# A change to a kernel

A Trainium2 kernel in raw Bass for eight cores. Each change is traced through the code before it is run; then its result is given, and at the end why.

## The inputs

From the reference program:

~~~python
kernel_name = 'mk_seq_postln_d1_jaxref_1024_168f1f'
def setup_inputs(seed: int = 0):
    np.random.seed(seed)
    _w = jnp.asarray
    def _L0_attn_setup():
        import jax, jax.numpy as jnp
        import numpy as np
        EMBED_DIM = 1024
        NUM_HEADS = 16
        HEAD_DIM = EMBED_DIM // NUM_HEADS
        def _kernel_exp(x):
            return jnp.exp(x - jnp.max(x, axis=-1, keepdims=True))
        key = jax.random.key(seed)
        ks = jax.random.split(key, 9)
        s = 1.0 / np.sqrt(EMBED_DIM)
        inp = {'x': jax.random.normal(ks[0], (4, 8192, EMBED_DIM), dtype=jnp.float32)}
        for i, name in enumerate(['q', 'k', 'v', 'o']):
            inp[f'W{name}'] = jax.random.uniform(ks[1 + 2 * i], (EMBED_DIM, EMBED_DIM), jnp.float32, -s, s)
            inp[f'b{name}'] = jax.random.uniform(ks[2 + 2 * i], (EMBED_DIM,), jnp.float32, -s, s)
        return inp
    _L0_attn_in = _L0_attn_setup()
    def _L0_ffn_setup():
        import jax, jax.numpy as jnp
        import numpy as np
        EPS = 1e-05
        def _quantize(W):
            gamma = jnp.mean(jnp.abs(W))
            return jnp.clip(jnp.round(W / (gamma + EPS)), -1.0, 1.0)
        key = jax.random.key(seed)
        k_x, k_w1, k_b1, k_w2, k_b2 = jax.random.split(key, 5)
        n_embd = 1024
        d_ff = 4 * n_embd
        B, S = (4, 4096)
        bound1 = 1.0 / np.sqrt(n_embd)
        bound2 = 1.0 / np.sqrt(d_ff)
        x = jax.random.normal(k_x, (B, S, n_embd), dtype=jnp.float32)
        W1 = jax.random.uniform(k_w1, (d_ff, n_embd), jnp.float32, -bound1, bound1)
        b1 = jax.random.uniform(k_b1, (d_ff,), jnp.float32, -bound1, bound1)
        W2 = jax.random.uniform(k_w2, (n_embd, d_ff), jnp.float32, -bound2, bound2)
        b2 = jax.random.uniform(k_b2, (n_embd,), jnp.float32, -bound2, bound2)
        return {'x': x, 'W1': W1, 'b1': b1, 'W2': W2, 'b2': b2}
    _L0_ffn_in = _L0_ffn_setup()
    _d = {
        "L0_attn_x": _L0_attn_in["x"],
        "L0_attn_Wq": _L0_attn_in["Wq"],
        "L0_attn_bq": _L0_attn_in["bq"],
        "L0_attn_Wk": _L0_attn_in["Wk"],
        "L0_attn_bk": _L0_attn_in["bk"],
        "L0_attn_Wv": _L0_attn_in["Wv"],
        "L0_attn_bv": _L0_attn_in["bv"],
        "L0_attn_Wo": _L0_attn_in["Wo"],
        "L0_attn_bo": _L0_attn_in["bo"],
        "L0_ffn_W1": _L0_ffn_in["W1"],
        "L0_ffn_b1": _L0_ffn_in["b1"],
        "L0_ffn_W2": _L0_ffn_in["W2"],
        "L0_ffn_b2": _L0_ffn_in["b2"],
    }
    _x0 = _d["L0_attn_x"]
    _d["L0_attn_x"] = jax.random.normal(jax.random.fold_in(jax.random.key(seed), 1), (16, 2048, 1024), dtype=_x0.dtype)
    del _x0
    return _d
~~~

## The kernel

This version passes the check below. Parts that the changes do not touch are left out, as marked.

~~~python
import numpy as np
import concourse.bass as bass
import concourse.mybir as mybir
from concourse.bass_utils import run_bass_kernel_spmd
# ... lines 5 to 12 stand in the diff
NCORES = 8
NSEQ = 2
S = 2048
D = 1024
H = 16
# ... lines 18 to 24 left out
NJ = 16
NPAIR = NG * NJ
NU = 16
EPS_LN = 1e-5
EPS_Q = 1e-5
EPS_DEN = 1e-6
# ... lines 31 to 39 stand in the diff
AT_WO = AT_M0 + 32768
AT_REST = AT_WO + 32768
SB_END = 212864
# ... lines 43 to 64 left out
    for P in range(NPAIR):
# ... lines 66 to 73 left out
def build_program():
    nc = bass.Bass("TRN2", target_bir_lowering=False)
    xfm = nc.dram_tensor("xfm", [NSEQ, NP, 128, S], F32, kind="ExternalInput").ap()
    xtm = nc.dram_tensor("xtm", [NSEQ, NT, 128, D], F32, kind="ExternalInput").ap()
    wqT = nc.dram_tensor("wqT", [NP, 128, D], F32, kind="ExternalInput").ap()
    wkT = nc.dram_tensor("wkT", [NP, 128, D], F32, kind="ExternalInput").ap()
    wvT = nc.dram_tensor("wvT", [NP, 128, D], F32, kind="ExternalInput").ap()
    woT = nc.dram_tensor("woT", [NP, 128, D], F32, kind="ExternalInput").ap()
    w1r = nc.dram_tensor("w1r", [F4C, 128, NP, 128], F32, kind="ExternalInput").ap()
    w2r = nc.dram_tensor("w2r", [F4C, 128, D], F32, kind="ExternalInput").ap()
    bqd = nc.dram_tensor("bqd", [D], F32, kind="ExternalInput").ap()
    bkd = nc.dram_tensor("bkd", [D], F32, kind="ExternalInput").ap()
    bvd = nc.dram_tensor("bvd", [D], F32, kind="ExternalInput").ap()
    bod = nc.dram_tensor("bod", [D], F32, kind="ExternalInput").ap()
    b1d = nc.dram_tensor("b1d", [128, F4C], F32, kind="ExternalInput").ap()
    b2d = nc.dram_tensor("b2d", [D], F32, kind="ExternalInput").ap()
    out = nc.dram_tensor("out", [NSEQ, NT, 128, D], F32, kind="ExternalOutput").ap()
    w1t = nc.dram_tensor("w1t", [NJ, 128, 7, 512], F8, kind="Internal").ap()
    w2t = nc.dram_tensor("w2t", [7, 128, NJ, 512], F8, kind="Internal").ap()
    x1td = nc.dram_tensor("x1td", [NG, 128, NP, 512], F32, kind="Internal").ap()
# ... lines 94 to 100 stand in the diff
            g = nc.sbuf_tensor(f"pad{at}_{specs[0][0]}", [128, at // 4], F32)
            g.__enter__()
            open_.append(g)
        size = at
        for name, shape, dt in specs:
# ... lines 106 to 108 left out
            size += -(-int(np.prod(shape[1:])) * {F32: 4, BF16: 2, F16: 2, F8: 1}[dt] // 32) * 32
        assert size <= end, (specs[0][0], size, end)
        for g in reversed(open_):
            g.__exit__(None, None, None)
        return got
    def two(m, name):
# ... lines 115 to 123 stand in the diff
              [(f"xgl{i}", [128, NP, 128], BF16) for i in range(4)])
    xg = [m[f"xg{i}"] for i in range(4)]
    xgl = [m[f"xgl{i}"] for i in range(4)]
# ... lines 127 to 133 left out
    m = stack(AT_REST, SB_END, [("wv_h", [128, NP, D], BF16), ("wv_l", [128, NP, D], BF16),
                                ("wrc0", [128, D], F32), ("wrc1", [128, D], F32),
                                ("bk_r", [128, D], F32), ("bv_r", [128, D], F32),
                                ("kkern0", [128, D], F32), ("kkern1", [128, D], F32),
# ... lines 138 to 144 stand in the diff
    m = stack(AT_M0, AT_WO, [("m0_h", [128, NP, D], BF16), ("m0_l", [128, NP, D], BF16)])
    mh, ml = [m["m0_h"], wo_h], [m["m0_l"], wo_l]
    m = stack(AT_REST, SB_END, [("bq_r", [128, D], F32), ("ksrep", [128, D], F32),
# ... lines 148 to 158 left out
                                ("nma0", [128, H], F32), ("nma1", [128, H], F32),
                                ("den0", [128, H], F32), ("den1", [128, H], F32),
# ... lines 161 to 164 left out
    m = stack(AT_WQ, AT_M0, [("xq0", [128, 4, 256], F32), ("xq1", [128, 4, 256], F32),
# ... lines 166 to 173 left out
    boph, bopl, s1p, u2p = [m["boph0"]], [m["bopl0"]], two(m, "s1p"), two(m, "u2p")
    m = stack(AT_M0, AT_REST, [("w1s", [128, NJ, 7, 4, 128], F8),
                               ("u3p0", [128, 256], F32), ("u3p1", [128, 256], F32)])
    w1s, u3p = m["w1s"], two(m, "u3p")
# ... lines 178 to 181 left out
    st11, st12, st21, st22 = (two(m, f"st{q}") for q in (11, 12, 21, 22))
# ... lines 183 to 204 left out
    ra, rb, lA12, lS4 = two(m, "ra"), two(m, "rb"), m["lA12"], m["lS4"]
# ... lines 206 to 209 left out
    lA22, s1u, u2u, u3u = m["lA22"], two(m, "s1u"), two(m, "u2u"), two(m, "u3u")
# ... lines 211 to 219 left out
    PB = [ps(f"p{i}") for i in range(8)]
    p0, p1, p2, p3, p4, p5, p6, p7 = PB
    mbank = (p2, p3, p4, p5)
    def mk(name):
        g = nc.semaphore(name)
        h = g.__enter__()
        held.append(g)
        return h
    def mks(name, n):
        return [mk(f"{name}{i}") for i in range(n)]
    d_bk, d_bv, d_b1, d_bq, d_bo, d_b2 = (mk(f"d_{n}") for n in ("bk", "bv", "b1", "bq", "bo", "b2"))
    d_xg, d_wrc, d_wsl, d_wsp, d_xt = mks("d_xg", 4), mks("d_wrc", 2), mks("d_wsl", 2), mks("d_wsp", 2), mks("d_xt", 2)
    d_gam, d_gamb, d_kso, d_ksr = mk("d_gam"), mk("d_gamb"), mk("d_kso"), mk("d_ksr")
    d_w1t, d_x1t, d_x1b = mk("d_w1t"), mks("d_x1t", 2), mks("d_x1b", 2)
    d_w1, d_xq, d_vsl, d_vst = mks("d_w1", 4), mks("d_xq", 4), mks("d_vsl", 2), mks("d_vst", 2)
    d_h11, d_h12, d_h21, d_h22 = mks("d_h11", 2), mks("d_h12", 2), mks("d_h21", 2), mks("d_h22", 2)
    d_w2, d_a11, d_a21, d_a12 = mks("d_w2", 4), mk("d_a11"), mk("d_a21"), mk("d_a12")
    d_a22, d_ra, d_rb = mks("d_a22", 2), mks("d_ra", 2), mks("d_rb", 2)
    d_oa, d_ob = mks("d_oa", 2), mks("d_ob", 2)
    g_con, g_kvz = mk("g_con"), mk("g_kvz")
    t_k, t_v, t_kv, t_gam, t_kst = mk("t_k"), mk("t_v"), mk("t_kv"), mk("t_gam"), mk("t_kst")
    t_q, t_kvt, t_m, t_qtr, t_o, t_x1 = mk("t_q"), mk("t_kvt"), mk("t_m"), mk("t_qtr"), mk("t_o"), mk("t_x1")
    t_p, t_u = mk("t_p"), mk("t_u")
    s_wkh, s_sph, s_kexp = mk("s_wkh"), mk("s_sph"), mk("s_kexp")
    s_kvt, s_mh, s_qexp, s_qTh, s_x1T, s_ln1 = (mk(f"s_{n}") for n in ("kvt", "mh", "qexp", "qTh", "x1T", "ln1"))
# ... lines 245 to 251 stand in the diff
    v_xtb, v_o, v_ln1, v_x1b = mk("v_xtb"), mk("v_o"), mk("v_ln1"), mk("v_x1b")
    v_db1, v_xt, v_xo, v_v2 = mk("v_db1"), mk("v_xt"), mk("v_xo"), mk("v_v2")
    v_u2, v_u3, v_c22, v_c21, v_c12 = mk("v_u2"), mk("v_u3"), mk("v_c22"), mk("v_c21"), mk("v_c12")
    v_lA11, v_lS2, v_lS3, v_lS1, v_lA22, v_lA12, v_lS4 = (
        mk(f"v_{n}") for n in ("lA11", "lS2", "lS3", "lS1", "lA22", "lA12", "lS4"))
    v_S1, v_S2, v_S3, v_S4 = mk("v_S1"), mk("v_S2"), mk("v_S3"), mk("v_S4")
    v_uu2, v_uu3, v_ln2 = mk("v_uu2"), mk("v_uu3"), mk("v_ln2")
    v_res = mk("v_res")
    v_c = mk("v_c")
# ... lines 261 to 272 left out
    def slab_free(u):
# ... lines 274 to 276 left out
        kind, k = uses[b][n - 1]
# ... lines 278 to 290 left out
    def load_slab(e, kind, k, src):
# ... lines 292 to 295 left out
        e.dma_start(out=wsl[b][:], in_=src).then_inc(slab_full((kind, k))[0], 16)
    def sync_program(e):
# ... lines 298 to 326 left out
        def load_rest(u):
# ... lines 328 to 331 left out
            e.dma_start(out=rb[u % 2][:], in_=x1bd[tb, :, :]).then_inc(d_rb[u % 2], 16)
            e.dma_start(out=ra[u % 2][:], in_=x1bd[ta, :, :]).then_inc(d_ra[u % 2], 16)
        e.dma_start(out=bk_r[:], in_=bkd[None, :].broadcast_to([128, D])).then_inc(d_bk, 16)
        e.dma_start(out=bv_r[:], in_=bvd[None, :].broadcast_to([128, D])).then_inc(d_bv, 16)
        e.dma_start(out=b1_c[:], in_=b1d[:, :]).then_inc(d_b1, 16)
# ... lines 337 to 341 left out
        for t in range(NTT):
            if t + 1 < NTT:
                load_x(e, t + 1)
            if t < NT:
# ... lines 346 to 353 stand in the diff
                for q in (2 * (t - NT), 2 * (t - NT) + 1):
                    load_slab(e, "q", q, slab_src(t - NT + NJ * (q % 2)))
        for n in range(3):
# ... lines 357 to 359 left out
        e.wait_ge(v_qc, 4 * NJ)
# ... lines 361 to 384 left out
        for P in range(NPAIR):
# ... lines 386 to 435 left out
    def tensor_program(e):
# ... lines 437 to 449 left out
        def kv(t):
# ... lines 451 to 455 left out
            for pr in range(8):
                off = (pr % 3) * 129
                last = e.matmul(PB[4 + pr // 3][:, off:off + 129],
# ... lines 459 to 461 left out
                                stop=(i == NT - 1 and (pr % 3 == 2 or pr == 7)))
            last.then_inc(t_kv, 1)
        def boundary(si):
            e.wait_ge(v_kvev, 3 * si + 3)
            e.wait_ge(v_gfin, 3)
            e.transpose(p7[0:8, 0:128], kvacc[si][:].rearrange("p (a b) -> p a b", b=129)[:, :, 128],
                        ident[:]).then_inc(t_kst, 1)
        def kv_transposed(si):
            e.wait_ge(g_kvz, 16 * (si + 1))
            if si == 0:
# ... lines 472 to 474 left out
            for rr in range(2):
                for k in range(4):
                    pr = 4 * rr + k
                    last = e.transpose((p6, p7)[rr][:, k * 128:(k + 1) * 128],
                                       kvacc[si][:, pr * 129:pr * 129 + 128], ident[:])
# ... lines 480 to 536 left out
        def ffn1(P):
            g, j = divmod(P, NJ)
            banks = PB[4 * (P % 2):4 * (P % 2) + 4]
            for i in range(7):
                bank = banks[B1_BANK[i]]
                if i == 0:
# ... lines 543 to 548 left out
                    else:
                        e.wait_ge(s_h11, P - 1)
                elif i == 1 and P >= 2:
                    e.wait_ge(v_c21, P - 1)
                elif i == 2:
# ... lines 554 to 559 left out
                    else:
                        e.wait_ge(v_u3, P - 1)
                elif i == 3:
                    if P == 2:
                        e.wait_ge(s_x1T, 2 * NTT)
                    elif P >= 3:
                        e.wait_ge(v_c12, P - 1)
                elif i == 4:
                    e.wait_ge(s_s1, P + 1)
                elif i == 5:
                    e.wait_ge(v_u2, P + 1)
                elif i == 6:
                    e.wait_ge(v_c22, P + 1)
# ... lines 573 to 581 left out
        def ffn2(u):
# ... lines 583 to 585 left out
            for i in range(7):
# ... lines 587 to 592 left out
                if i == 0:
                    if u < 2:
                        e.wait_ge(s_h11, NPAIR - 1 + u)
                    else:
                        e.wait_ge(v_c, 4 * (u - 2) + 3)
                elif i == 1:
                    if u < 2:
                        e.wait_ge(v_c21, NPAIR - 1 + u)
                    else:
                        e.wait_ge(v_c, 4 * (u - 2) + 2)
                elif i == 2:
                    if u < 2:
                        e.wait_ge(v_u3, NPAIR - 1 + u)
                    else:
                        e.wait_ge(v_uu3, u - 1)
                elif i == 3:
                    if u < 2:
                        e.wait_ge(v_c12, NPAIR - 1 + u)
# ... lines 611 to 623 left out
        for t in range(NTT):
# ... lines 625 to 631 left out
            if t % NT:
                kv(t - 1)
            if t == NT - 1:
# ... lines 635 to 640 stand in the diff
            if t == NTT - 1:
                kv(t)
        for n in range(NTT + 2):
# ... lines 644 to 664 left out
        for P in range(NPAIR):
            if P == 2:
                e.wait_ge(v_u3, 1)
                e.wait_ge(v_c12, 1)
# ... lines 669 to 672 left out
    def scalar_program(e):
        def split_hi(k):
# ... lines 675 to 677 left out
            e.activation(wh[:, c, :], wsl[b][:], AF.Identity).then_inc(s_sph, 1)
        def kv_hi(si):
# ... lines 680 to 683 left out
            for rr in range(2):
                e.wait_ge(t_kvt, 2 * si + rr + 1)
                e.activation(kvTh[:, 4 * rr:4 * rr + 4, :].rearrange("p a b -> p (a b)"), (p6, p7)[rr][:, :],
                             AF.Identity).then_inc(s_kvt, 1)
        def m_hi(si):
            for k in range(16):
                pr, hf = divmod(k, 2)
                e.wait_ge(t_m, 16 * si + k + 1)
                e.activation(mh[si][:, pr, hf * 512:hf * 512 + 512], mbank[k % 4][:, :], AF.Identity).then_inc(s_mh, 1)
# ... lines 693 to 695 left out
        def q_hi(n):
            for rr in range(2):
# ... lines 698 to 700 left out
                e.activation(qTh[n % 2][:, 4 * rr:4 * rr + 4, :].rearrange("p a b -> p (a b)"), (p4, p5)[rr][:, :],
                             AF.Identity).then_inc(s_qTh, 1)
        def x1_turned(n):
            banks = (p2, p3) if n == NTT - 1 else (p6, p7)
            for rr in range(2):
# ... lines 706 to 708 left out
                e.activation(x1T[n % 2][:, 4 * rr:4 * rr + 4, :].rearrange("p a b -> p (a b)"), banks[rr][:, :],
                             AF.Identity).then_inc(s_x1T, 1)
        def ln1_sum(n):
            b = n % 2
            e.wait_ge(v_o, 2 * n + 2)
            e.activation(junk[:], x1[b][:], AF.Identity, accum_out=lnt[:, b:b + 1]).then_inc(s_ln1, 1)
        def ln1_rest(n):
# ... lines 716 to 722 left out
            e.activation(lnt[:, 8 + b:9 + b], lnt[:, 6 + b:7 + b], AF.Ln, bias=epsc[:, 0:1]).then_inc(s_ln1, 1)
            e.wait_ge(s_ln1, 6 * n + 3)
            e.activation(lnt[:, 10 + b:11 + b], lnt[:, 8 + b:9 + b], AF.Exp, scale=-0.5).then_inc(s_ln1, 1)
            e.wait_ge(s_ln1, 6 * n + 4)
            e.activation(lnt[:, 12 + b:13 + b], lnt[:, 2 + b:3 + b], AF.Identity,
                         scale=lnt[:, 10 + b:11 + b]).then_inc(s_ln1, 1)
            e.wait_ge(s_ln1, 6 * n + 5)
            e.activation(x1[b][:], x1[b][:], AF.Identity, bias=lnt[:, 12 + b:13 + b],
                         scale=lnt[:, 10 + b:11 + b]).then_inc(s_ln1, 1)
        def x_operand_hi(g, i):
# ... lines 733 to 747 left out
            e.activation(boph[g % 2][:, i, :, :], src[:], AF.Identity).then_inc(s_xo, 1)
        def f1_start(P):
            b = P % 2
# ... lines 751 to 757 stand in the diff
            bt, jj = divmod(P, 4)
            e.wait_ge(t_p, 7 * P + 5)
# ... lines 760 to 768 stand in the diff
            e.wait_ge(v_c21, P + 1)
            e.activation(st21[bt % 2][:, :, jj, :], st21[bt % 2][:, :, jj, :], AF.Relu,
                         bias=db1[:, j:j + 1]).then_inc(s_h21, 1)
        def ln2_sums(u):
            b = u % 2
            e.wait_ge(v_c, 4 * u + 2)
            e.activation(junk2[:], rb[b][:], AF.Identity, accum_out=lnt2[:, 1:2]).then_inc(s_ln2, 1)
            e.wait_ge(v_c, 4 * u + 4)
            e.wait_ge(s_ln2, 8 * u + 1)
            e.activation(junk2[:], ra[b][:], AF.Identity, accum_out=lnt2[:, 0:1]).then_inc(s_ln2, 1)
        def ln2_rest(u):
            b = u % 2
            e.wait_ge(v_ln2, 4 * u + 2)
            e.activation(junk2[:], rb[b][:], AF.Square, scale=LN2_SQ, bias=lnt2[:, 5:6],
                         accum_out=lnt2[:, 7:8]).then_inc(s_ln2, 1)
            e.wait_ge(s_ln2, 8 * u + 3)
            e.activation(junk2[:], ra[b][:], AF.Square, scale=LN2_SQ, bias=lnt2[:, 4:5],
# ... lines 786 to 789 left out
            e.activation(lnt2[:, 10:12], lnt2[:, 8:10], AF.Exp, scale=-0.5).then_inc(s_ln2, 1)
            e.wait_ge(v_ln2, 4 * u + 4)
            e.activation(rb[b][:], rb[b][:], AF.Identity, bias=lnt2[:, 13:14], scale=lnt2[:, 11:12]).then_inc(s_ln2, 1)
            e.activation(ra[b][:], ra[b][:], AF.Identity, bias=lnt2[:, 12:13], scale=lnt2[:, 10:11]).then_inc(s_ln2, 1)
        for c in range(NP):
            e.wait_ge(d_wrc[c % 2], 16 * (c // 2 + 1))
            e.activation(wk_h[:, c, :], wrc[c % 2][:], AF.Identity).then_inc(s_wkh, 1)
# ... lines 797 to 827 left out
        for P in range(NPAIR):
# ... lines 829 to 837 left out
        for u in range(NU):
# ... lines 839 to 844 left out
            e.activation(s1u[b][:], PB[4 * b][:, :], AF.Identity).then_inc(s_us1, 1)
# ... lines 846 to 849 left out
    def vector_program(e):
# ... lines 851 to 854 left out
        def x_lo(n):
            e.wait_ge(d_xg[n % 4], 16 * (n // 4 + 1))
            e.tensor_tensor(xgl[n % 4][:], xg[n % 4][:], xgh[n % 4], op=OP.subtract).then_inc(v_xl, 1)
        def split_lo(k):
# ... lines 859 to 861 left out
            e.scalar_tensor_tensor(wl[:, c, :], wsl[b][:], 1.0, wh[:, c, :],
                                   op0=OP.mult, op1=OP.subtract).then_inc(v_spl, 1)
        def gamma_slab(g):
            e.wait_ge(*slab_full(("gam", g)))
            e.tensor_reduce(absps[:, g:g + 1], wsl[g % 2][:], axis=AX.X, op=OP.add,
                            apply_absolute_value=True).then_inc(v_gam, 1)
        def gamma_end():
            e.wait_ge(v_gam, NSLAB)
            e.tensor_reduce(absps[:, 64:65], absps[:, 0:32], axis=AX.X, op=OP.add).then_inc(v_gfin, 1)
# ... lines 871 to 883 stand in the diff
                e.wait_ge(*slab_full(("q", q)))
                if q == 0:
                    e.wait_ge(v_thr, 4)
                else:
                    e.wait_ge(v_qt, q)
                e.tensor_scalar(scr0[:], wsl[r][:], thr[:, 1:2], None, op0=OP.is_lt,
                                saturate=False).then_inc(v_qlt, 1)
                e.wait_ge(v_qlt, q + 1)
# ... lines 892 to 895 left out
                e.scalar_tensor_tensor(dst, wsl[r][:].rearrange("p (a b) -> p a b", a=2), thr[:, 0:1],
                                       scr0[:].rearrange("p (a b) -> p a b", a=2),
                                       op0=OP.is_gt, op1=OP.subtract, saturate=False).then_inc(v_qt, 1)
            e.wait_ge(v_qt, 2 * j + 2)
            e.tensor_tensor(qout[:, W1_S1, :], qout[:, W1_A21, :], qout[:, W1_A22, :], op=OP.add,
                            saturate=False).then_inc(v_qc, 1)
            e.tensor_tensor(qout[:, W1_S3, :], qout[:, W1_A11, :], qout[:, W1_A21, :], op=OP.subtract,
                            saturate=False).then_inc(v_qc, 1)
            e.wait_ge(v_qc, 4 * j + 1)
            e.tensor_tensor(qout[:, W1_S2, :], qout[:, W1_S1, :], qout[:, W1_A11, :], op=OP.subtract,
                            saturate=False).then_inc(v_qc, 1)
            e.wait_ge(v_qc, 4 * j + 3)
            e.tensor_tensor(qout[:, W1_S4, :], qout[:, W1_A12, :], qout[:, W1_S2, :], op=OP.subtract,
                            saturate=False).then_inc(v_qc, 1)
        def quant_w2(k):
# ... lines 911 to 919 left out
            elif step in (1, 3):
# ... lines 921 to 924 left out
                e.scalar_tensor_tensor(dst, vsl[r][:].rearrange("p (a b) -> p a b", a=2), thr[:, 2:3],
                                       vscr[:].rearrange("p (a b) -> p a b", a=2),
                                       op0=OP.is_gt, op1=OP.subtract, saturate=False).then_inc(v_v2, 1)
# ... lines 928 to 932 left out
        def boundary(si):
# ... lines 934 to 941 left out
            e.tensor_copy(ksrow[:, :], p7[0:8, 0:128]).then_inc(v_ksr, 1)
        def kv_lo(si):
            for rr in range(2):
                e.wait_ge(s_kvt, 2 * si + rr + 1)
                e.scalar_tensor_tensor(kvTl[:, 4 * rr:4 * rr + 4, :].rearrange("p a b -> p (a b)"),
                                       (p6, p7)[rr][:, :], 1.0,
                                       kvTh[:, 4 * rr:4 * rr + 4, :].rearrange("p a b -> p (a b)"),
                                       op0=OP.mult, op1=OP.subtract).then_inc(v_kvt, 1)
        def m_lo(si):
            for k in range(16):
# ... lines 952 to 954 left out
                e.scalar_tensor_tensor(ml[si][:, pr, cols], mbank[k % 4][:, :], 1.0, mh[si][:, pr, cols],
                                       op0=OP.mult, op1=OP.subtract).then_inc(v_ml, 1)
        def q_out(n):
# ... lines 958 to 960 left out
            for hf, bank in ((0, p0), (1, p1)):
                e.scalar_tensor_tensor(qb[n % 2][:, hf * 512:hf * 512 + 512], bank[:, :], 1.0,
                                       bq_r[:, hf * 512:hf * 512 + 512], op0=OP.mult, op1=OP.add).then_inc(v_qev, 1)
        def q_max(n):
            b = n % 2
            e.wait_ge(v_qev, 2 * n + 2)
            e.tensor_reduce(one(nm[b]), heads(qb[b]), axis=AX.X, op=OP.max, negate=True).then_inc(v_qmax, 1)
# ... lines 968 to 970 left out
            e.tensor_tensor(heads(qs[b]), heads(qb[b]), one(nm[b]).broadcast_to([128, H, HD]),
                            op=OP.add).then_inc(v_qsub, 1)
        def q_norm(n):
# ... lines 974 to 977 left out
            e.tensor_tensor(qb[b][:], qs[b][:], ksrep[:], op=OP.mult).then_inc(v_qd, 1)
            e.wait_ge(v_qd, 4 * n + 1)
            e.tensor_reduce(one(den[b]), heads(qb[b]), axis=AX.X, op=OP.add).then_inc(v_qd, 1)
            e.wait_ge(v_qd, 4 * n + 2)
            e.tensor_scalar(den[b][:], den[b][:], EPS_DEN, None, op0=OP.add).then_inc(v_qd, 1)
            e.wait_ge(v_qd, 4 * n + 3)
            e.reciprocal(den[b][:], den[b][:]).then_inc(v_qd, 1)
            e.wait_ge(v_qd, 4 * n + 4)
            e.tensor_tensor(heads(qs[b]), heads(qs[b]), one(den[b]).broadcast_to([128, H, HD]),
                            op=OP.mult).then_inc(v_qn, 1)
        def q_lo(n):
            for rr in range(2):
                e.wait_ge(s_qTh, 2 * n + rr + 1)
                e.scalar_tensor_tensor(qTl[n % 2][:, 4 * rr:4 * rr + 4, :].rearrange("p a b -> p (a b)"),
                                       (p4, p5)[rr][:, :], 1.0,
                                       qTh[n % 2][:, 4 * rr:4 * rr + 4, :].rearrange("p a b -> p (a b)"),
                                       op0=OP.mult, op1=OP.subtract).then_inc(v_qTl, 1)
        def residual_bias(n):
# ... lines 996 to 998 left out
            e.tensor_tensor(xt[n % 2][:], xt[n % 2][:], bo_r[:], op=OP.add).then_inc(v_xtb, 1)
        def o_out(n):
# ... lines 1001 to 1005 left out
            for hf, bank in ((0, p2), (1, p3)):
                e.scalar_tensor_tensor(x1[b][:, hf * 512:hf * 512 + 512], bank[:, :], 1.0,
                                       xt[b][:, hf * 512:hf * 512 + 512], op0=OP.mult, op1=OP.add).then_inc(v_o, 1)
        def ln1_mean(n):
            b = n % 2
            e.wait_ge(s_ln1, 6 * n + 1)
            e.tensor_scalar(lnt[:, 2 + b:3 + b], lnt[:, b:b + 1], -1.0 / D, None, op0=OP.mult).then_inc(v_ln1, 1)
            e.tensor_scalar(lnt[:, 4 + b:5 + b], lnt[:, b:b + 1], -(D ** -1.5), None, op0=OP.mult).then_inc(v_ln1, 1)
        def x1_bias(n):
# ... lines 1015 to 1020 left out
            e.tensor_tensor(x1b[b][:], x1[b][:], b2_r[:], op=OP.add).then_inc(v_x1b, 1)
        def x_operand(g, k):
            if k in (0, 1, 3, 6):
                if k == 0:
                    e.wait_ge(d_xq[0], 16 * (g + 1))
                    e.wait_ge(d_xq[1], 16 * (g + 1))
                    e.tensor_tensor(tT1[:], xq[1][:], xq[0][:], op=OP.subtract).then_inc(v_xt, 1)
                elif k == 1:
                    e.wait_ge(d_xq[3], 16 * (g + 1))
                    e.wait_ge(v_xt, 4 * g + 1)
                    e.tensor_tensor(tT2[:], xq[3][:], tT1[:], op=OP.subtract).then_inc(v_xt, 1)
                elif k == 3:
                    e.tensor_tensor(tT3[:], xq[3][:], xq[1][:], op=OP.subtract).then_inc(v_xt, 1)
                else:
                    e.wait_ge(d_xq[2], 16 * (g + 1))
                    e.wait_ge(v_xt, 4 * g + 2)
                    e.tensor_tensor(tN4[:], xq[2][:], tT2[:], op=OP.subtract).then_inc(v_xt, 1)
            else:
# ... lines 1039 to 1041 left out
                e.tensor_tensor(bopl[g % 2][:, i, :, :], src[:], boph[g % 2][:, i, :, :],
                                op=OP.subtract).then_inc(v_xo, 1)
        def f1_out(P):
            b = P % 2
            bt, jj = divmod(P, 4)
            k1, k64, k7, k5 = PB[4 * b:4 * b + 4]
            def st(a):
                return a[bt % 2][:, :, jj, :]
            def sq(a):
# ... lines 1051 to 1071 stand in the diff
        def h_a11(u):
            e.wait_ge(d_a11, 16 * (u + 1))
            if u:
                e.wait_ge(t_u, 7 * (u - 1) + 1)
            low(lA11, fA11, v_lA11)
        def h_s3(u):
# ... lines 1078 to 1081 left out
            e.scalar_tensor_tensor(fS3[:], fA21[:], 0.0, fA11[:], op0=OP.max, op1=OP.subtract).then_inc(v_S3, 1)
# ... lines 1083 to 1085 left out
        def h_s1(u):
# ... lines 1087 to 1089 left out
            e.scalar_tensor_tensor(fS1[:], fA21[:], 0.0, fA22[u % 2][:], op0=OP.max, op1=OP.add).then_inc(v_S1, 1)
        def h_s2(u):
            e.wait_ge(v_S1, u + 1)
            e.tensor_tensor(fS2[:], fS1[:], fA11[:], op=OP.subtract).then_inc(v_S2, 1)
# ... lines 1094 to 1108 left out
        def h_s4(u):
            e.wait_ge(v_S2, u + 1)
            e.wait_ge(t_u, 7 * u) if u else e.wait_ge(t_p, 7 * NPAIR)
            e.tensor_tensor(fS4[:], fA12[:], fS2[:], op=OP.subtract).then_inc(v_S4, 1)
# ... lines 1113 to 1115 left out
        def ln2_mean(u):
            e.wait_ge(s_ln2, 8 * u + 2)
            e.tensor_scalar(lnt2[:, 2:4], lnt2[:, 0:2], -1.0 / D, None, op0=OP.mult).then_inc(v_ln2, 1)
            e.tensor_scalar(lnt2[:, 4:6], lnt2[:, 0:2], -LN2_SQ / D, None, op0=OP.mult).then_inc(v_ln2, 1)
        def ln2_var(u):
            e.wait_ge(s_ln2, 8 * u + 4)
            e.tensor_scalar(lnt2[:, 6:8], lnt2[:, 6:8], 1.0 / (D * LN2_SQ * LN2_SQ), EPS_LN,
                            op0=OP.mult, op1=OP.add).then_inc(v_ln2, 1)
        def ln2_shift(u):
            e.wait_ge(s_ln2, 8 * u + 6)
            e.tensor_tensor(lnt2[:, 12:14], lnt2[:, 2:4], lnt2[:, 10:12], op=OP.mult).then_inc(v_ln2, 1)
        def c12_out(u):
# ... lines 1128 to 1134 stand in the diff
            e.wait_ge(t_u, 7 * u + 2)
            e.wait_ge(s_us1, u + 1)
            e.scalar_tensor_tensor(u2u[b][:], PB[4 * b + 1][:, :], 1.0, s1u[b][:],
# ... lines 1138 to 1144 stand in the diff
            e.scalar_tensor_tensor(u3u[b][:], PB[4 * b + 2][:, :], 1.0, u2u[b][:],
# ... lines 1146 to 1169 stand in the diff
            e.wait_ge(s_wkh, c + 1)
            e.scalar_tensor_tensor(wk_l[:, c, :], wrc[c % 2][:], 1.0, wk_h[:, c, :],
                                   op0=OP.mult, op1=OP.subtract).then_inc(v_wkl, 1)
            split_lo(c)
        for t in range(NTT):
# ... lines 1175 to 1185 left out
                quant_w1(i)
            e.wait_ge(t_k, t + 1)
            if t == 0:
# ... lines 1189 to 1195 stand in the diff
                                   op0=OP.mult, op1=OP.add).then_inc(v_kev, 1)
            e.scalar_tensor_tensor(kkern[kb][:, 512:1024], p1[:, :], 1.0, bk_r[:, 512:1024],
                                   op0=OP.mult, op1=OP.add).then_inc(v_kev, 1)
# ... lines 1199 to 1201 left out
            e.tensor_reduce(one(nm1), heads(kkern[kb]), axis=AX.X, op=OP.max, negate=True).then_inc(v_kmax, 1)
            e.wait_ge(v_kmax, t + 1)
            e.tensor_tensor(heads(kkern[kb]), heads(kkern[kb]), one(nm1).broadcast_to([128, H, HD]),
                            op=OP.add).then_inc(v_ksub, 1)
# ... lines 1206 to 1209 left out
            e.scalar_tensor_tensor(vh[:, 0:4, 0:128], p2[:, :], 1.0, bv_r[:, 0:512],
                                   op0=OP.mult, op1=OP.add).then_inc(v_vev, 1)
            e.scalar_tensor_tensor(vh[:, 4:8, 0:128], p3[:, :], 1.0, bv_r[:, 512:1024],
# ... lines 1213 to 1218 stand in the diff
        x_lo(NTT)
        x_lo(NTT + 1)
        boundary(1)
# ... lines 1222 to 1257 left out
        for P in range(NPAIR):
# ... lines 1259 to 1316 left out
    def gpsimd_program(e):
# ... lines 1318 to 1320 left out
        def boundary(si):
# ... lines 1322 to 1334 left out
            e.dma_start(out=ksum_hbm[si, :].rearrange("(a b) -> a b", a=8), in_=ksrow[:, :]).then_inc(d_kso, 16)
        def store_h(bt):
            g, jb = divmod(bt, 4)
            for q, st, done, sem in ((0, st11, s_h11, d_h11), (3, st22, s_h22, d_h22),
                                     (1, st21, s_h21, d_h21), (2, st12, v_c12, d_h12)):
                e.wait_ge(done, 4 * bt + 4)
                e.dma_start(out=hd[g, q, :, :, 4 * jb:4 * jb + 4, :].rearrange("s p j t -> p s j t"),
                            in_=st[bt % 2][:]).then_inc(sem[bt % 2], 16)
        e.memset(ident[:], 0.0).then_inc(g_con, 1)
        e.wait_ge(g_con, 1)
        e.affine_select(out=ident[:], in_=ident[:], compare_op=OP.not_equal, fill=1.0, base=0,
# ... lines 1346 to 1350 left out
        e.memset(epsc[:], EPS_LN).then_inc(g_con, 1)
        for c in range(NP):
            split_load(c)
        for t in range(8):
# ... lines 1355 to 1361 stand in the diff
            e.dma_start(out=w1t[j, :, :, :], in_=qout[:, 1:8, :]).then_inc(d_w1t, 16)
        boundary(1)
        for n in range(NTT):
# ... lines 1365 to 1369 left out
        for P in range(NPAIR):
# ... lines 1371 to 1378 left out
        for u in range(NU):
# ... lines 1380 to 1382 left out
            e.dma_start(out=out[tb // NT, tb % NT, :, :], in_=rb[b][:]).then_inc(d_ob[b], 16)
            e.wait_ge(s_ln2, 8 * u + 8)
            e.dma_start(out=out[ta // NT, ta % NT, :, :], in_=ra[b][:]).then_inc(d_oa[b], 16)
        for b in range(2):
# ... lines 1387 to 1391 left out
            e.wait_ge(d_h12[b], 16 * NPAIR // 8)
            e.wait_ge(d_h21[b], 16 * NPAIR // 8)
            e.wait_ge(d_h22[b], 16 * NPAIR // 8)
# ... lines 1395 to 1401 stand in the diff
            sync_program(e)
        @block.tensor
# ... lines 1404 to 1452 left out
    return np.concatenate(parts, axis=0).reshape(16, S, D)
~~~

## The check

Each version is built for the chip and then run in the instruction-level simulator with its race detector on. The run must end, and the outputs must be finite and agree with the reference within bounds. A version can fail by a data race, a semaphore race, a deadlock, NaN or inf, wrong values, a read of memory that it has not written, or a refusal by the build. The simulator fills memory that was never written with NaN and refuses most reads of bytes that still belong to an earlier tile.

## Change 1, to the kernel above

~~~diff
--- before.py
+++ after.py
@@ -5,8 +5,8 @@
 from concourse.alu_op_type import AluOpType
 F32 = mybir.dt.float32
 BF16 = mybir.dt.bfloat16
+F16 = mybir.dt.float16
 F8 = mybir.dt.float8e4
-F16 = mybir.dt.float16
 AF = mybir.ActivationFunctionType
 AX = mybir.AxisListType
 OP = AluOpType
@@ -31,9 +31,11 @@
 NW1 = F4 * D
 NW2 = D * F4
 LN2_SQ = 1.0 / 512
+H_LIN = 1100.0
+H_FULL = 2.0 ** 20
 NSLAB = 64
 AT_COM = 0
-AT_WQ = 1312
+AT_WQ = 1376
 AT_XG = AT_WQ + 32768
 AT_KV = AT_XG + 24576
 AT_M0 = AT_KV + 8256
@@ -94,7 +96,7 @@
     x1bd = nc.dram_tensor("x1bd", [NTT, 128, D], F32, kind="Internal").ap()
     hd = nc.dram_tensor("hd", [NG, 4, 2, 128, NJ, 128], F32, kind="Internal").ap()
     ksum_hbm = nc.dram_tensor("ksum_hbm", [NSEQ, D], F32, kind="Internal").ap()
-    gam_hbm = nc.dram_tensor("gam_hbm", [2, 1], F32, kind="Internal").ap()
+    gam_hbm = nc.dram_tensor("gam_hbm", [3, 1], F32, kind="Internal").ap()
     def stack(at, end, specs):
         got, open_ = {}, []
         if at:
@@ -115,9 +117,9 @@
         return [m[name + "0"], m[name + "1"]]
     m = stack(AT_COM, AT_WQ, [("ident", [128, 128], F32), ("b1_c", [128, F4C], F32), ("db1", [128, NJ], F32),
                               ("thr", [128, 4], F32), ("gsum2", [2, 1], F32), ("epsc", [128, 1], F32),
-                              ("ksrow", [8, 128], F32)])
-    ident, b1_c, db1, thr, gsum2, epsc, ksrow = (
-        m[n] for n in ("ident", "b1_c", "db1", "thr", "gsum2", "epsc", "ksrow"))
+                              ("ksrow", [8, 128], F32), ("bmx", [1, 1], F32), ("hs", [128, 2], F32)])
+    ident, b1_c, db1, thr, gsum2, epsc, ksrow, bmx, hs = (
+        m[n] for n in ("ident", "b1_c", "db1", "thr", "gsum2", "epsc", "ksrow", "bmx", "hs"))
     m = stack(AT_WQ, AT_XG, [("wq_h", [128, NP, D], BF16), ("wq_l", [128, NP, D], BF16)])
     wq_h, wq_l = m["wq_h"], m["wq_l"]
     m = stack(AT_XG, AT_KV, [(f"xg{i}", [128, NP, 128], F32) for i in range(4)] +
@@ -138,7 +140,7 @@
                                 ("vprime0", [128, 8 * 129], F32), ("vprime1", [128, 8 * 129], F32),
                                 ("wsl0", [128, D], F32), ("wsl1", [128, D], F32),
                                 ("scr0", [128, D], F8), ("qout", [128, 8, 512], F8),
-                                ("nm1", [128, H], F32), ("absps", [128, 72], F32)])
+                                ("nm1", [128, H], F32), ("absps", [128, 80], F32)])
     wv_h, wv_l, bk_r, bv_r = m["wv_h"], m["wv_l"], m["bk_r"], m["bv_r"]
     wrc, kkern, vprime, wsl = two(m, "wrc"), two(m, "kkern"), two(m, "vprime"), two(m, "wsl")
     scr0, qout, nm1, absps = m["scr0"], m["qout"], m["nm1"], m["absps"]
@@ -245,7 +247,7 @@
     s_s1, s_h11, s_h21, s_h22, s_xo = mk("s_s1"), mk("s_h11"), mk("s_h21"), mk("s_h22"), mk("s_xo")
     s_us1, s_ln2 = mk("s_us1"), mk("s_ln2")
     v_xl, v_wkl, v_spl, v_gam = mk("v_xl"), mk("v_wkl"), mk("v_spl"), mk("v_gam")
-    v_gfin, v_thr, v_qlt, v_qt, v_qc = mk("v_gfin"), mk("v_thr"), mk("v_qlt"), mk("v_qt"), mk("v_qc")
+    v_gfin, v_bmx, v_thr, v_qlt, v_qt, v_qc = mk("v_gfin"), mk("v_bmx"), mk("v_thr"), mk("v_qlt"), mk("v_qt"), mk("v_qc")
     v_kev, v_kmax, v_ksub, v_vev = mk("v_kev"), mk("v_kmax"), mk("v_ksub"), mk("v_vev")
     v_kvev, v_ksr, v_kvt, v_ml = mk("v_kvev"), mk("v_ksr"), mk("v_kvt"), mk("v_ml")
     v_qev, v_qmax, v_qsub, v_qd, v_qn, v_qTl = (mk(f"v_{n}") for n in ("qev", "qmax", "qsub", "qd", "qn", "qTl"))
@@ -346,8 +348,8 @@
                 for g in range(4 * t, 4 * t + 4):
                     load_slab(e, "gam", g, slab_src(g))
                 if t == NT - 1:
-                    for k in range(2):
-                        e.wait_ge(d_gam, 16)
+                    e.wait_ge(d_gam, 32)
+                    for k in range(3):
                         e.dma_start(out=absps[:, 66 + k:67 + k],
                                     in_=gam_hbm[k, :][None, :].broadcast_to([128, 1])).then_inc(d_gamb, 16)
             else:
@@ -635,6 +637,8 @@
                 e.wait_ge(v_gfin, 2)
                 e.wait_ge(g_con, 4)
                 e.transpose(p7[0:2, 0:128], absps[:, 64:66], ident[:]).then_inc(t_gam, 1)
+                e.wait_ge(v_bmx, 1)
+                e.transpose(p7[0:1, 128:256], absps[:, 72:73], ident[:]).then_inc(t_gam, 1)
                 kv(t)
             if t == NT:
                 boundary(0)
@@ -751,7 +755,9 @@
             e.wait_ge(t_p, 7 * P + 1)
             if P >= 2:
                 e.wait_ge(v_u2, P - 1)
-            e.activation(s1p[b][:], PB[4 * b][:, 0:256], AF.Identity,
+            if P == 0:
+                e.wait_ge(v_db1, 2)
+            e.activation(s1p[b][:], PB[4 * b][:, 0:256], AF.Identity, scale=hs[:, 1:2],
                          bias=b1_c[:, P % NJ:P % NJ + 1]).then_inc(s_s1, 1)
         def f1_rest(P):
             b, j = P % 2, P % NJ
@@ -760,9 +766,7 @@
             if bt >= 2 and jj == 0:
                 e.wait_ge(d_h11[bt % 2], 16 * (bt // 2))
             e.activation(st11[bt % 2][:, :, jj, :], PB[4 * b][:, 0:256].rearrange("p (s t) -> p s t", t=128),
-                         AF.Relu, bias=b1_c[:, j:j + 1]).then_inc(s_h11, 1)
-            if P == 0:
-                e.wait_ge(v_db1, 1)
+                         AF.Relu, scale=hs[:, 1:2], bias=b1_c[:, j:j + 1]).then_inc(s_h11, 1)
             e.wait_ge(v_c22, P + 1)
             e.activation(st22[bt % 2][:, :, jj, :], st22[bt % 2][:, :, jj, :], AF.Relu,
                          bias=db1[:, j:j + 1]).then_inc(s_h22, 1)
@@ -871,13 +875,25 @@
             e.tensor_reduce(absps[:, 65:66], absps[:, 32:64], axis=AX.X, op=OP.add).then_inc(v_gfin, 1)
             e.wait_ge(t_gam, 1)
             e.tensor_reduce(gsum2[:, 0:1], p7[0:2, 0:128], axis=AX.X, op=OP.add).then_inc(v_gfin, 1)
-            e.wait_ge(d_gamb, 32)
+            e.wait_ge(t_gam, 2)
+            e.tensor_reduce(bmx[:, 0:1], p7[0:1, 128:256], axis=AX.X, op=OP.max).then_inc(v_bmx, 1)
+            e.wait_ge(d_gamb, 48)
             for k, nw in ((0, NW1), (1, NW2)):
                 e.tensor_scalar(thr[:, 2 * k:2 * k + 1], absps[:, 66 + k:67 + k], 0.5 / nw, 0.5 * EPS_Q,
                                 op0=OP.mult, op1=OP.add).then_inc(v_thr, 1)
                 e.wait_ge(v_thr, 2 * k + 1)
                 e.tensor_scalar(thr[:, 2 * k + 1:2 * k + 2], thr[:, 2 * k:2 * k + 1], -1.0, None,
                                 op0=OP.mult).then_inc(v_thr, 1)
+        def hidden_scale():
+            e.tensor_scalar(hs[:, 0:1], absps[:, 68:69], H_LIN, 1.0 / H_FULL, op0=OP.add, op1=OP.mult).then_inc(v_thr, 1)
+            e.wait_ge(v_thr, 5)
+            e.tensor_scalar(hs[:, 0:1], hs[:, 0:1], 1.0, None, op0=OP.max).then_inc(v_thr, 1)
+            e.wait_ge(v_thr, 6)
+            e.reciprocal(hs[:, 1:2], hs[:, 0:1]).then_inc(v_thr, 1)
+            e.wait_ge(v_thr, 7)
+            e.tensor_scalar(b1_c[:], b1_c[:], hs[:, 1:2], None, op0=OP.mult).then_inc(v_db1, 1)
+            e.wait_ge(v_db1, 1)
+            e.tensor_tensor(db1[:], b1_c[:, NJ:2 * NJ], b1_c[:, 0:NJ], op=OP.subtract).then_inc(v_db1, 1)
         def quant_w1(j):
             for r in range(2):
                 q = 2 * j + r
@@ -1051,21 +1067,21 @@
                 return a[:, 0:256].rearrange("p (s t) -> p s t", t=128)
             e.wait_ge(t_p, 7 * P + 2)
             e.wait_ge(s_s1, P + 1)
-            e.scalar_tensor_tensor(u2p[b][:], k64[:, 0:256], 1.0, s1p[b][:], op0=OP.mult, op1=OP.add).then_inc(v_u2, 1)
+            e.scalar_tensor_tensor(u2p[b][:], k64[:, 0:256], hs[:, 1:2], s1p[b][:], op0=OP.mult, op1=OP.add).then_inc(v_u2, 1)
             e.wait_ge(t_p, 7 * P + 3)
             e.wait_ge(v_u2, P + 1)
-            e.scalar_tensor_tensor(u3p[b][:], k7[:, 0:256], 1.0, u2p[b][:], op0=OP.mult, op1=OP.add).then_inc(v_u3, 1)
+            e.scalar_tensor_tensor(u3p[b][:], k7[:, 0:256], hs[:, 1:2], u2p[b][:], op0=OP.mult, op1=OP.add).then_inc(v_u3, 1)
             e.wait_ge(t_p, 7 * P + 4)
             e.wait_ge(v_u3, P + 1)
             if bt >= 2 and jj == 0:
                 e.wait_ge(d_h22[bt % 2], 16 * (bt // 2))
                 e.wait_ge(d_h21[bt % 2], 16 * (bt // 2))
                 e.wait_ge(d_h12[bt % 2], 16 * (bt // 2))
-            e.scalar_tensor_tensor(st(st22), sq(k5), 1.0, sq(u3p[b]), op0=OP.mult, op1=OP.add).then_inc(v_c22, 1)
+            e.scalar_tensor_tensor(st(st22), sq(k5), hs[:, 1:2], sq(u3p[b]), op0=OP.mult, op1=OP.add).then_inc(v_c22, 1)
             e.wait_ge(t_p, 7 * P + 6)
-            e.scalar_tensor_tensor(st(st21), sq(k64), 1.0, sq(u3p[b]), op0=OP.mult, op1=OP.add).then_inc(v_c21, 1)
+            e.scalar_tensor_tensor(st(st21), sq(k64), hs[:, 1:2], sq(u3p[b]), op0=OP.mult, op1=OP.add).then_inc(v_c21, 1)
             e.wait_ge(t_p, 7 * P + 7)
-            e.scalar_tensor_tensor(st(st12), sq(k5), 1.0, sq(u2p[b]), op0=OP.mult, op1=OP.add).then_inc(v_c12, 1)
+            e.scalar_tensor_tensor(st(st12), sq(k5), hs[:, 1:2], sq(u2p[b]), op0=OP.mult, op1=OP.add).then_inc(v_c12, 1)
         def low(dst, f, sem):
             e.tensor_tensor(dst[:], f[:], cut(f, "p c (t two) -> p c t two")[:, :, :, 1],
                             op=OP.subtract).then_inc(sem, 1)
@@ -1128,7 +1144,7 @@
             b = u % 2
             e.wait_ge(t_u, 7 * u + 7)
             e.wait_ge(v_res, 3 * u + 1)
-            e.scalar_tensor_tensor(ra[b][:, 512:1024], PB[4 * b + 3][:, :], 1.0, ra[b][:, 512:1024],
+            e.scalar_tensor_tensor(ra[b][:, 512:1024], PB[4 * b + 3][:, :], hs[:, 0:1], ra[b][:, 512:1024],
                                    op0=OP.mult, op1=OP.add).then_inc(v_c, 1)
         def u2_out(u):
             b = u % 2
@@ -1138,7 +1154,8 @@
                                    op0=OP.mult, op1=OP.add).then_inc(v_uu2, 1)
             e.wait_ge(v_uu2, u + 1)
             e.wait_ge(d_ra[b], 16 * (u // 2 + 1))
-            e.tensor_tensor(ra[b][:, 512:1024], ra[b][:, 512:1024], u2u[b][:], op=OP.add).then_inc(v_res, 1)
+            e.scalar_tensor_tensor(ra[b][:, 512:1024], u2u[b][:], hs[:, 0:1], ra[b][:, 512:1024],
+                                   op0=OP.mult, op1=OP.add).then_inc(v_res, 1)
         def u3_out(u):
             b = u % 2
             e.wait_ge(t_u, 7 * u + 3)
@@ -1146,24 +1163,26 @@
                                    op0=OP.mult, op1=OP.add).then_inc(v_uu3, 1)
             e.wait_ge(v_uu3, u + 1)
             e.wait_ge(d_rb[b], 16 * (u // 2 + 1))
-            e.tensor_tensor(rb[b][:, 512:1024], rb[b][:, 512:1024], u3u[b][:], op=OP.add).then_inc(v_res, 1)
-            e.tensor_tensor(rb[b][:, 0:512], rb[b][:, 0:512], u3u[b][:], op=OP.add).then_inc(v_res, 1)
+            e.scalar_tensor_tensor(rb[b][:, 512:1024], u3u[b][:], hs[:, 0:1], rb[b][:, 512:1024],
+                                   op0=OP.mult, op1=OP.add).then_inc(v_res, 1)
+            e.scalar_tensor_tensor(rb[b][:, 0:512], u3u[b][:], hs[:, 0:1], rb[b][:, 0:512],
+                                   op0=OP.mult, op1=OP.add).then_inc(v_res, 1)
         def c22_out(u):
             b = u % 2
             e.wait_ge(t_u, 7 * u + 4)
             e.wait_ge(v_res, 3 * u + 2)
-            e.scalar_tensor_tensor(rb[b][:, 512:1024], PB[4 * b + 3][:, :], 1.0, rb[b][:, 512:1024],
+            e.scalar_tensor_tensor(rb[b][:, 512:1024], PB[4 * b + 3][:, :], hs[:, 0:1], rb[b][:, 512:1024],
                                    op0=OP.mult, op1=OP.add).then_inc(v_c, 1)
         def c21_out(u):
             b = u % 2
             e.wait_ge(t_u, 7 * u + 5)
             e.wait_ge(v_res, 3 * u + 3)
-            e.scalar_tensor_tensor(rb[b][:, 0:512], PB[4 * b + 1][:, :], 1.0, rb[b][:, 0:512],
+            e.scalar_tensor_tensor(rb[b][:, 0:512], PB[4 * b + 1][:, :], hs[:, 0:1], rb[b][:, 0:512],
                                    op0=OP.mult, op1=OP.add).then_inc(v_c, 1)
         def c11_out(u):
             b = u % 2
             e.wait_ge(t_u, 7 * u + 6)
-            e.scalar_tensor_tensor(ra[b][:, 0:512], PB[4 * b][:, :], 1.0, ra[b][:, 0:512],
+            e.scalar_tensor_tensor(ra[b][:, 0:512], PB[4 * b][:, :], hs[:, 0:1], ra[b][:, 0:512],
                                    op0=OP.mult, op1=OP.add).then_inc(v_c, 1)
         x_lo(0)
         for c in range(NP):
@@ -1189,7 +1208,8 @@
                 e.wait_ge(d_bk, 16)
                 e.wait_ge(d_bv, 16)
                 e.wait_ge(d_b1, 16)
-                e.tensor_tensor(db1[:], b1_c[:, NJ:2 * NJ], b1_c[:, 0:NJ], op=OP.subtract).then_inc(v_db1, 1)
+                e.tensor_reduce(absps[:, 72:73], b1_c[:], axis=AX.X, op=OP.max,
+                                apply_absolute_value=True).then_inc(v_bmx, 1)
             if t >= 2:
                 e.wait_ge(t_kv, t - 1)
             e.scalar_tensor_tensor(kkern[kb][:, 0:512], p0[:, :], 1.0, bk_r[:, 0:512],
@@ -1213,6 +1233,7 @@
                                    op0=OP.mult, op1=OP.add).then_inc(v_vev, 1)
             if t == NT - 1:
                 gamma_end()
+                hidden_scale()
             if t == NT:
                 boundary(0)
                 quant_w1(0)
@@ -1355,7 +1376,9 @@
             split_load(8 + 2 * t)
             split_load(9 + 2 * t)
         e.wait_ge(v_gfin, 3)
-        e.dma_start(out=gam_hbm[:, :], in_=gsum2[:, :]).then_inc(d_gam, 16)
+        e.dma_start(out=gam_hbm[0:2, :], in_=gsum2[:, :]).then_inc(d_gam, 16)
+        e.wait_ge(v_bmx, 2)
+        e.dma_start(out=gam_hbm[2:3, :], in_=bmx[:, :]).then_inc(d_gam, 16)
         boundary(0)
         for j in range(NJ):
             e.wait_ge(v_qc, 4 * (j + 1))
@@ -1395,7 +1418,7 @@
             e.wait_ge(d_vst[b], 16 * NJ // 2)
         e.wait_ge(d_w1t, 16 * NJ)
         e.wait_ge(d_kso, 32)
-        e.wait_ge(d_gam, 16)
+        e.wait_ge(d_gam, 32)
     with nc.Block() as block:
         @block.sync
         def _(e):
~~~

### Trace

1. The diff, in order.
- F16 is moved; H_LIN and H_FULL are added; AT_WQ goes from 1312 to 1376.
- `gam_hbm` becomes [3, 1]; `bmx` [1,1] and `hs` [128,2] join the common stack; `absps` grows from 72 to 80 columns.
- Semaphore `v_bmx` is added.
- Sync waits `d_gam` 32 and loads three columns, absps 66 to 68.
- Tensor adds a transpose of `absps[:, 72:73]` into `p7[0:1, 128:256]`, incrementing `t_gam`.
- Scalar: `f1_start` and the st11 activation take scale `hs[:, 1:2]`; the `v_db1` wait moves to `f1_start` and becomes 2.
- Vector: a max-reduce of p7 into `bmx`, `d_gamb` 48, the new `hidden_scale`, scalars of 1.0 replaced by `hs` columns in `f1_out`, and residual and output adds scaled by `hs[:, 0:1]`.
- Vector at t = 0: db1 gives way to an abs-max of `b1_c` into absps 72.
- GpSimd: two DMAs into `gam_hbm`; the final wait becomes 32.

2. Space. The common stack is ident 512, b1_c 128 (32 columns), db1 64, thr 32, gsum2 32, epsc 32, ksrow 512, which is 1312. With bmx 32 and hs 32 it is 1376, exactly AT_WQ. Then AT_XG = 34144, AT_KV = 58720, AT_M0 = 66976, AT_WO = 99744, AT_REST = 132512, leaving 80352 bytes to SB_END. The first-phase stack is 32768 (wv) + 8192 (wrc) + 8192 (bk_r, bv_r) + 8192 (kkern) + 8256 (vprime) + 8192 (wsl) + 1024 + 4096 + 64 + 320 = 79296, which fits. The other stacks that end at SB_END have left-out lines, so their totals cannot be formed; they lose 64 bytes.

3. Who writes absps 72? At t = 0 the reduce follows `e.wait_ge(d_b1, 16)` and increments `v_bmx` to 1. Tensor waits `e.wait_ge(v_bmx, 1)`, and `g_con` 4 was already waited for ident. The source bytes are therefore ready. The second increment of `v_bmx` happens only after `t_gam` reaches 2, so the wait for 1 has a single source.

4. Does the new transpose disturb bank p7? Tensor at t = 15 issues, in this order:
 `e.transpose(p7[0:2, 0:128], absps[:, 64:66], ident[:]).then_inc(t_gam, 1)`
 `e.wait_ge(v_bmx, 1)`
 `e.transpose(p7[0:1, 128:256], absps[:, 72:73], ident[:]).then_inc(t_gam, 1)`
Vector in `gamma_end` does `e.wait_ge(t_gam, 1)` and then reduces `p7[0:2, 0:128]`. When `t_gam` reaches 1, Vector may start that read. The second transpose has only the `v_bmx` wait before it, met since t = 0, so it may be writing at that time. The columns are disjoint: 0 to 127 against 128 to 255, bytes 0 to 511 against 512 to 1023. Both lie in one 2 KiB bank, and both are in partitions 0 to 31.

5. Is there any edge between that read and that write? The read completes with `v_gfin` 3. Tensor waits `v_gfin` 2 before the first transpose and nothing about 3 before the second; its wait for 3 stands in `boundary`, later. In the other direction Vector waits `t_gam` 2 only after issuing the reduce of `gsum2`. Neither side orders the pair. The Trainium skill's PSUM page says that a TensorE write and a VectorE read of the same bank and quadrant at once raise PSUM_COLLISION even at disjoint columns, and that guarding must be by bank, not address. The first transpose signals at its completion, while the next one is already queued right behind it, so the overlap is also likely in time. This one stays open.

6. Is p7 guarded elsewhere? The second Vector reduce of `p7[0:1, 128:256]` waits `t_gam` 2, so both transposes are done. The `kv` matmuls use `PB[4 + pr // 3]`, pr // 3 in 0..2, so p4 to p6. `boundary(0)` on Tensor waits `v_kvev` 3 before writing p7. Its Vector increments are in left-out lines; Vector's own boundary call at t = 16 is issued after `gamma_end`. Only the pair of step 5 is plainly unordered.

7. Could the new waits deadlock? Vector waits `t_gam` 2, which Tensor supplies with `v_bmx` at 1. GpSimd then waits `v_gfin` 3 and `v_bmx` 2, both given by Vector before it waits `d_gamb` 48. Two DMAs bring `d_gam` to 32, Sync then issues three loads, and 3 x 16 = 48. No cycle appears. Waiting for the sum of both `d_gam` DMAs is the full count, so no partial count is trusted.

8. `hidden_scale`: `v_thr` stands at 4 after the loop over k. The first operation reads absps 68, covered by the wait for 48. The waits for 5, 6 and 7 cover each read after write. `b1_c` is scaled in place, then db1 is formed after `v_db1` 1. Scalar's first use of `hs` and `b1_c` in P = 0 waits `v_db1` 2, and `f1_rest` follows on the same queue. Was the removed wait for 1 covering something else? It covered db1 for st22, which the earlier wait for 2 now covers.

9. Values. hs0 = max((bmax + 1100) / 2^20, 1) = 1, and the reciprocal is 1. Hidden terms use scale hs1 with the bias scaled equally, and the s1, u2, u3 chain is scaled once per term. In the second product u2u and u3u are unscaled sums, multiplied once by hs0 on addition; the other PSUM terms likewise. The arithmetic agrees with the former result.

10. Legality. Each Vector instruction has one PSUM tensor at most; `hs` is a [128,1] fp32 pointer scalar in SBUF. The [1,128] fp32 transpose output fits one bank. Partitions all start at 0, so no differing-quadrant input pair arises.

11. Weighing: no refusal, cycle, wrong value or unwritten read was found in the printed lines. The fault is the second transpose into p7 beside Vector's first reduce from the same bank with no ordering. It is unordered on every schedule, though it depends on the check treating bank sharing as a conflict, since the bytes differ. The expected failure is a PSUM bank conflict reported at t = 15.

Verdict before the run: it fails with a data race (chance of passing: 17 in 100).

### Result

The version failed with a data race.

~~~text
PsumBankConflict: PSUM bank conflict (core 0): DVE READ(p7) and the earlier PE WRITE(p7) both use PSUM bank 7, partitions 0-31, and nothing orders them: the earlier instruction is PE instruction #1658 and engine DVE is only synchronized with PE instructions through #1657.
Prior Instruction I-2583 :  PE Matmult out=[dt.float32@p7_set+128:[[512, 1], [1, 128]]] in=[dt.float32@ident_set:[[128, 128], [1, 128]], dt.float32@absps_set+72:[[80, 128], [1, 1]]] start_tensor_calc=True stop_tensor_calc=True is_transpose=True tile_size=(128, 32) tile_position=(0, 0)  update:S[t_gam]++1
Current Instruction I-20694 : DVE TensorReduce out=[dt.float32@gsum2_set:[[1, 2], [1, 1]]] in=[dt.float32@p7_set:[[512, 2], [1, 128]]] op=AluOpType.add axis=AxisListType.X  update:S[v_gfin]++1
~~~

## Trying a fix

Steps 4 and 5 found it: PE #1658 is the `absps[:, 72:73]` transpose, while DVE is synchronized only through #1657 when `gsum2` reduces bank 7. The first reduce needs `t_gam` 2. Tensor's `boundary` likewise guards p7 only through `v_gfin` 3, before the `bmx` read; it gains `v_bmx` 2.

~~~diff
--- before.py
+++ after.py
@@ -467,4 +467,5 @@
             e.wait_ge(v_kvev, 3 * si + 3)
             e.wait_ge(v_gfin, 3)
+            e.wait_ge(v_bmx, 2)
             e.transpose(p7[0:8, 0:128], kvacc[si][:].rearrange("p (a b) -> p a b", b=129)[:, :, 128],
                         ident[:]).then_inc(t_kst, 1)
@@ -874,7 +875,6 @@
             e.tensor_reduce(absps[:, 64:65], absps[:, 0:32], axis=AX.X, op=OP.add).then_inc(v_gfin, 1)
             e.tensor_reduce(absps[:, 65:66], absps[:, 32:64], axis=AX.X, op=OP.add).then_inc(v_gfin, 1)
-            e.wait_ge(t_gam, 1)
+            e.wait_ge(t_gam, 2)
             e.tensor_reduce(gsum2[:, 0:1], p7[0:2, 0:128], axis=AX.X, op=OP.add).then_inc(v_gfin, 1)
-            e.wait_ge(t_gam, 2)
             e.tensor_reduce(bmx[:, 0:1], p7[0:1, 128:256], axis=AX.X, op=OP.max).then_inc(v_bmx, 1)
             e.wait_ge(d_gamb, 48)
~~~

Both transposes complete before either p7 reduce starts, and Tensor's next write to p7 follows both reads. No cycle arises: the second transpose needs `v_gfin` 2 and `v_bmx` 1, both given before Vector waits for `t_gam` 2. No space or count changes. The remaining risk is a later fault, in the scaled hidden path or in left-out lines, that the first report hid; that risk looks small. Chance of passing: 86 in 100.

The patched version passed the check.

The pass confirms the cure: the reported PE–DVE pair is now ordered, with the whole change kept; it was not run on a chip. It gives up the overlap of the second transpose with the first reduce. The two waits were tested together, so the pass does not show that the one in `boundary` is needed. The words before the patch, that `boundary` guards p7 "only through `v_gfin` 3", go too far: `e.wait_ge(v_kvev, 3 * si + 3)` stands there too, and its increments are left out, so the printed lines do not show that the second wait was missing.

## Why change 1 failed

The deciding rule, from the message and the Trainium skill's PSUM page, is that PSUM is guarded by bank and quadrant, not by address. Before the change one gamma transpose wrote p7, so `t_gam` 1 covered it.

A chip is exposed too: the page reports PSUM_COLLISION and mostly wrong read data for a TensorE write overlapping a VectorE read, even at disjoint columns.

The trace in hindsight. Step 5 decided it, and the message confirms the pair it left open. Of the other steps, 2 and 4 hold: the byte totals recount to 1376, 80352 and 79296, and the columns are disjoint inside one bank. Step 11's doubt, whether the check counts disjoint bytes in one bank as a conflict, is settled: it does. Step 5's remark that overlap in time is likely was a guess, which the result does not measure. Step 6 rested on left-out `v_kvev` increments; no run shows whether the second reduce and the `boundary` transpose were already ordered, and the patched version adds a wait for exactly that pair.

To carry over. When an access is added to a PSUM bank that another engine also uses, check that it is ordered, either before or after, against each of that engine's accesses in the same bank and quadrant, even where the columns are disjoint. Here the reader could wait for the second write, as in the patch, or the second write could wait for the read.
